# A change to a kernel

A Trainium2 kernel in raw Bass. Each change is traced through the code before it is run; then its result is given, and at the end why.

## The inputs

The reference program's inputs, by name, type and shape:

~~~text
L0_attn_x: float32 [16, 256, 128]
L0_attn_a_log: float32 [128, 16]
L0_attn_b: float32 [128, 16]
L0_attn_c: float32 [128, 16]
L0_attn_dt_w: float32 [128, 128]
L0_attn_dt_b: float32 [128]
L0_attn_conv_w: float32 [128, 1, 3]
L0_attn_conv_b: float32 [128]
L0_ffn_ln_g: float32 [128]
L0_ffn_ln_b: float32 [128]
L0_ffn_Wq: float32 [128, 1024]
L0_ffn_Wk: float32 [128, 1024]
L0_ffn_Wv: float32 [128, 1024]
L0_ffn_q_scale: float32 [16, 1, 64]
L0_ffn_k_scale: float32 [16, 1, 64]
L0_ffn_Wo: float32 [1024, 128]
L0_ffn_gate_w: float32 [128, 8]
L0_ffn_gate_b: float32 [8]
L0_ffn_w1: float32 [8, 128, 512]
L0_ffn_b1: float32 [8, 512]
L0_ffn_w2: float32 [8, 512, 128]
L0_ffn_b2: float32 [8, 128]
~~~

## The kernel

This version passes the check below. Parts that the changes do not touch are left out, as marked.

~~~python
from contextlib import ExitStack
import numpy as np
import concourse.bass as bass
from concourse import mybir
from concourse.alu_op_type import AluOpType as ALU
F32 = mybir.dt.float32
F16 = mybir.dt.float16
BF16 = mybir.dt.bfloat16
ACT = mybir.ActivationFunctionType
AX = mybir.AxisListType
NSEQ, SEQ, D = 16, 256, 128
P = 128
T = SEQ // P
H, DH = 16, 64
NP = H // 2
HD = H * DH
NE, FF = 8, 512
FC = FF // P
DS = 16
NJ = 4 * T
NL = NP
VW = DH + 2
WS = 64.0
LN_EPS, L2_EPS = 1e-5, 1e-12
QK_SCALE = 10.0
DT_MIN, DT_MAX = 0.001, 0.1
MASKED = -1e9
LAST = NSEQ - 1
KG = 14
KN = 8
KO, KOA = 19, 2
KE = 9
KC = 5
def build(nc, x, a_log, b, c, dt_w, dt_b, conv_w, conv_b, ln_g, ln_b, Wq, Wk, Wv, q_scale, k_scale,
          Wo, gate_w, gate_b, w1, b1, w2, b2, out):
    ctx = ExitStack()
    with ctx:
        def sb(name, shape, dt=F32):
            return ctx.enter_context(nc.sbuf_tensor(name, shape, dt))
        def sem(name):
            return ctx.enter_context(nc.semaphore(name))
# ... lines 42 to 44 left out
        maskb = sb("maskb", [P, P], BF16)
        sel = sb("sel", [P, 8, P], BF16)
        wh = sb("wh", [P, 3 * HD], F16)
        wl = sb("wl", [P, 3 * HD], F16)
        w1h = sb("w1h", [P, NE * FF], F16)
        w1l = sb("w1l", [P, NE * FF], F16)
        w2s = sb("w2s", [P, NE * FC, D])
        wos = sb("wos", [P, HD // P, D])
        qsr = sb("qsr", [NP, P])
        ksr = sb("ksr", [NP, P])
        wcr = sb("wcr", [NP, P])
        wcol = sb("wcol", [P, NP])
        dtw = sb("dtw", [P, D])
# ... lines 58 to 67 left out
        b2s = sb("b2s", [NE, D])
# ... lines 69 to 108 left out
        OT = sb("OT", [P, NP, SEQ])
# ... lines 110 to 119 left out
        ge = sb("ge", [P, T, NE])
        gs = sb("gs", [P, T])
        grs = sb("grs", [P, T])
        gate = sb("gate", [P, T, P])
        gateT = sb("gateT", [P, SEQ])
        hid = sb("hid", [P, 2, FC, SEQ])
        acc = sb("acc", [P, T, D])
        gate_last = sb("gate_last", [P, T, P])
        acc_last = sb("acc_last", [P, T, D])
        aexp = sb("aexp", [P, DS, SEQ])
        xf = sb("xf", [P, SEQ])
        cv = sb("cv", [P, 2, SEQ])
        th = sb("th", [P, SEQ])
# ... lines 133 to 143 left out
        fin = sb("fin", [P, T, D])
        xres = sb("xres", [P, T, D])
        xb = sb("xb", [P, T, D])
        W1COLS = NE // 2 * FF
        W32 = raw[:, 0:6, :].rearrange("p a n -> p (a n)")
        W132 = hid[:, :, :, :].rearrange("p r c n -> p (r c n)")
        sel32 = P32[:, :, :, :].rearrange("p r a n -> p (r a n)")[:, 0:8 * P].rearrange("p (h k) -> p h k", h=8)
        S2 = ctx.enter_context(nc.psum_tensor("S2", [P, 2, 512], F32))
        O2 = ctx.enter_context(nc.psum_tensor("O2", [P, 2, 512], F32))
        O = [O2[:, n, :] for n in range(2)]
        J = [ctx.enter_context(nc.psum_tensor(f"J{n}", [P, 512], F32)) for n in range(2)]
        U = [ctx.enter_context(nc.psum_tensor(f"U{n}", [P, 512], F32)) for n in range(2)]
        names = """d_small d_cols d_wq d_wk d_wv d_w1 d_w2 d_wo x_loaded xres_loaded fin_free
            const_pool const_vec w_high w_low w1_high w1_low setup_tr setup_vec setup_act
            n_const g_vec g_root g_tr
            qk_ready qk_raw qk_sum n_vec n_act unit t_ready t_hi t_lo v_ready v_done
            m_ready mx_done mt_ready mt_done
            st_ready ex_done sel_done pv_done rr_done on_done ot_ready ot_done
            wo_ready wo_copied o_vec o_root o_act o_tr o_gate o_gT o_b2
            w1_ready gelu_done w2_ready acc_done
            c_vec dt_ready tanh_done a_done scan_done y_done
            y_tr e_vec e_root xb_done xy_done""".split()
        sems = {n: sem(n) for n in names}
        (d_small, d_cols, d_wq, d_wk, d_wv, d_w1, d_w2, d_wo, x_loaded, xres_loaded, fin_free,
         const_pool, const_vec, w_high, w_low, w1_high, w1_low, setup_tr, setup_vec, setup_act,
         n_const, g_vec, g_root, g_tr,
         qk_ready, qk_raw, qk_sum, n_vec, n_act, unit, t_ready, t_hi, t_lo, v_ready, v_done,
         m_ready, mx_done, mt_ready, mt_done,
         st_ready, ex_done, sel_done, pv_done, rr_done, on_done, ot_ready, ot_done,
         wo_ready, wo_copied, o_vec, o_root, o_act, o_tr, o_gate, o_gT, o_b2,
         w1_ready, gelu_done, w2_ready, acc_done,
         c_vec, dt_ready, tanh_done, a_done, scan_done, y_done,
         y_tr, e_vec, e_root, xb_done, xy_done) = (sems[n] for n in names)
        def tiles(ap):
            return ap.rearrange("(t p) d -> p t d", p=P)
        def bodies(prologue, body, tail):
            prologue()
            for i in range(NSEQ):
                body(i, older=i >= 2, old=i >= 1, new=i < LAST, newer=i < LAST - 1)
            tail()
        def from_one(eng, semaphore, value):
            if not isinstance(value, int) or value > 0:
                eng.wait_ge(semaphore, value)
        def chunk(t, kind, half):
            return 4 * half + 2 * t + kind
        def v_bank(s, j):
            return (J if s > 0 else U)[j % 2]
        def max_bank(s, p):
            return O2 if s == 0 and p % 2 == 1 else S2
        def gates_of(s):
            return gate_last if s == LAST else gate
        def sum_of(s):
            return acc_last if s == LAST else acc
        def split_h2(s):
            return (hTh, hTl) if s == LAST else (h2h, h2l)
        def z2_bank(s):
            return J[0][:, 0:SEQ] if s == LAST else U[0][:, 0:SEQ]
        def logits_bank(s):
            return J[0][:, SEQ:SEQ + T * NE] if s == LAST else U[1][:, 0:T * NE]
        def gate_bank(s):
            return J[1] if s == LAST else O[1]
        def y_bank(s):
            return S2[:, 1, 0:SEQ] if s == LAST else U[1][:, 0:SEQ]
        TURN_AT = {0: 0, 1: 2, 3: 4, 4: 6}
        MAX_AT = {1 + p: (p,) for p in range(NP)}
        block = ctx.enter_context(nc.Block())
        @block.sync
        def _(sp):
            def load_x(s):
                if not isinstance(s, int) or s > 0:
                    sp.wait_ge(g_vec, (s - 1) * KG + 10)
                sp.dma_start(xin[:, :, :], tiles(x[s])).then_inc(x_loaded, 16)
            def load_xres(s):
                if not isinstance(s, int) or s > 0:
                    sp.wait_ge(xb_done, s)
                sp.dma_start(xres[:, :, :], tiles(x[s])).then_inc(xres_loaded, 16)
            def store_out(s):
                sp.wait_ge(e_vec, (s + 1) * KE)
                sp.dma_start(tiles(out[s]), fin[:, :, :]).then_inc(fin_free, 16)
            def load_w1(half):
                if half == 1:
                    sp.wait_ge(w1_low, 1)
                e0 = half * NE // 2
                sp.dma_start(W132.rearrange("p (e f) -> p e f", e=NE // 2),
                             w1[e0:e0 + NE // 2].rearrange("e p f -> p e f")).then_inc(d_w1, 16)
            def prologue():
                load_x(0)
                sp.dma_start(W32[:, 0:HD], Wq).then_inc(d_wq, 16)
                sp.dma_start(W32[:, HD:2 * HD], Wk).then_inc(d_wk, 16)
                sp.dma_start(W32[:, 2 * HD:3 * HD], Wv).then_inc(d_wv, 16)
                sp.dma_start(qsr[:, :], q_scale.rearrange("(p a) o d -> p (a o d)", a=2)).then_inc(d_small, 16)
                sp.dma_start(ksr[:, :], k_scale.rearrange("(p a) o d -> p (a o d)", a=2)).then_inc(d_small, 16)
                load_x(1)
                for dst, src in ((al, a_log), (bs, b), (cs, c), (gws, gate_w), (b2s, b2)):
                    sp.dma_start(dst[:, :], src).then_inc(d_small, 16)
                sp.dma_start(grow[:, :], ln_g.partition_broadcast(P)).then_inc(d_small, 16)
                sp.dma_start(brow[:, :], ln_b.partition_broadcast(P)).then_inc(d_small, 16)
                sp.dma_start(gbrow[:, :], gate_b.partition_broadcast(P)).then_inc(d_small, 16)
                sp.dma_start(w2s[:, :, :].rearrange("p (e c) n -> p e c n", e=NE),
                             w2.rearrange("e (c p) n -> p e c n", p=P)).then_inc(d_w2, 16)
                sp.dma_start(wos[:, :, :], Wo.rearrange("(c p) n -> p c n", p=P)).then_inc(d_wo, 16)
                load_xres(0)
                load_w1(0)
            def body(i, older, old, new, newer):
                if newer:
                    load_x(i + 2)
                if not old:
                    load_w1(1)
                if old:
                    load_xres(i)
                if older:
                    store_out(i - 2)
            def tail():
                store_out(LAST - 1)
                store_out(LAST)
                sp.wait_ge(fin_free, 16 * (NSEQ + 1))
            bodies(prologue, body, tail)
        @block.tensor
        def _(pe):
            mm, tr = nc.tensor.matmul, nc.tensor.transpose
            def turn(s):
                pe.wait_ge(g_vec, s * KG + 10)
                if not isinstance(s, int) or s > 0:
                    pe.wait_ge(t_lo, s * NL - 1)
                for t in range(T):
                    tr(J[0][:, t * P:(t + 1) * P], xn[:, t, :], ident[:, :])
                for t in range(T):
                    last = tr(J[0][:, SEQ + t * P:SEQ + (t + 1) * P], z[:, t, :], ident[:, :])
                last.then_inc(g_tr, 1)
            def split(dst, t, w0, ready):
                hi, lo = hTh[:, t * P:(t + 1) * P], hTl[:, t * P:(t + 1) * P]
                mm(dst, hi, wh[:, w0:w0 + 512], start=True, stop=False)
                mm(dst, lo, wh[:, w0:w0 + 512], start=False, stop=False)
                mm(dst, hi, wl[:, w0:w0 + 512], start=False, stop=True).then_inc(ready, 1)
# ... lines 278 to 287 left out
            def project_v(s, j):
                if j >= 2:
                    pe.wait_ge(v_done, s * 2 * T + j - 1)
                elif s > 0:
                    pe.wait_ge(qk_raw, (s + 1) * NJ - 1 + j)
                t, w = divmod(j, 2)
                split(v_bank(s, j)[:, :], t, 2 * HD + w * 512, v_ready)
# ... lines 295 to 310 left out
            def scores_for_max(s, p):
                pe.wait_ge(t_hi, s * NL + 2 * (p // 2) + 2)
                if p == 0:
                    from_one(pe, ex_done, s * NP)
                    from_one(pe, wo_copied, s)
                elif s == 0:
                    from_one(pe, mx_done, 2 * (p - 1))
                else:
                    pe.wait_ge(mx_done, s * 2 * NP + 2 * p)
                bank = max_bank(s, p)
                for t in range(T):
                    for a in range(2):
                        r = slice(a * DH, (a + 1) * DH)
                        mm(bank[:, a, t * P:(2 * t + 1) * P], QTh[r, p, t * P:(t + 1) * P],
                           KTh[r, p, 0:(t + 1) * P], start=True, stop=False, skip_group_check=True)
                for a in range(2):
                    for c0 in (0, 2 * P):
                        last = mm(bank[:, a, c0:c0 + P], identb[:, :], maskb[:, :], start=False, stop=True,
                                  skip_group_check=True)
                last.then_inc(m_ready, 1)
            def turn_max(s, g):
                pe.wait_ge(mx_done, s * 2 * NP + NP * (g + 1))
                if g == 0:
                    if not isinstance(s, int) or s < LAST:
                        pe.wait_ge(g_vec, (s + 1) * KG + 12)
                    else:
                        pe.wait_ge(t_lo, (s + 1) * NL - 1)
                else:
                    pe.wait_ge(tanh_done, s + 1)
                for t in range(T):
                    last = tr(J[g][:, t * P:(t + 1) * P],
                              mxn[:, t, g, :], ident[:, :])
                last.then_inc(mt_ready, 1)
# ... lines 344 to 378 left out
            def turn_o(s, p):
                pe.wait_ge(on_done, s * NP + p + 1)
                for t in range(T):
                    last = tr(O[p % 2][:, t * P:(t + 1) * P], On[:, p % 2, t, :], ident[:, :])
                last.then_inc(ot_ready, 1)
# ... lines 384 to 424 left out
            def gated_b2(s):
                pe.wait_ge(o_vec, s * KO + 18)
                for t in range(T):
                    last = mm(gate_bank(s)[:, SEQ + t * P:SEQ + (t + 1) * P], gateT[0:NE, t * P:(t + 1) * P], b2s[:, :],
                              start=True, stop=True)
                last.then_inc(o_b2, 1)
            def expert_up(s, e):
                hi, lo = split_h2(s)
                for q in (2 * e, 2 * e + 1):
                    if q == 0:
                        pe.wait_ge(o_vec, s * KO + 10)
                    elif q == 1:
                        pe.wait_ge(o_vec, s * KO + 11)
                    if q >= 2 or s == LAST:
                        pe.wait_ge(gelu_done, s * NE * FC + 2 * (q - 1))
                    for m in range(2):
                        f = (2 * q + m) * P
                        dst = U[q % 2][:, m * SEQ:(m + 1) * SEQ]
                        mm(dst, w1h[:, f:f + P], hi[:, :], start=True, stop=False)
                        mm(dst, w1h[:, f:f + P], lo[:, :], start=False, stop=False)
                        last = mm(dst, w1l[:, f:f + P], hi[:, :], start=False, stop=True)
                    last.then_inc(w1_ready, 1)
            def expert_down(s, e, weighed):
                pe.wait_ge(gelu_done, s * NE * FC + FC * (e + 1))
                if s == LAST:
                    pe.wait_ge(acc_done, s * NE * T + T * (e - 1))
                elif e == 0:
                    pe.wait_ge(ot_done, weighed - 1)
                elif e == 1:
                    pe.wait_ge(o_vec, (s + 1) * KO)
                else:
                    pe.wait_ge(acc_done, s * NE * T + T * (e - 1))
                for t in range(T):
                    for m in range(FC):
                        last = mm(O[e % 2][:, t * P:(t + 1) * P], hid[:, e % 2, m, t * P:(t + 1) * P],
                                  w2s[:, e * FC + m, :], start=(m == 0), stop=(m == FC - 1))
                last.then_inc(w2_ready, 1)
            def step_sizes(s):
                pe.wait_ge(c_vec, s * KC + 3)
                pe.wait_ge(t_lo, (s + 1) * NL)
                mm(J[1][:, 0:SEQ], dtwT[:, :], xf[:, :], start=True, stop=True).then_inc(dt_ready, 1)
            def prologue():
                pe.wait_ge(const_vec, 3)
# ... lines 468 to 487 left out
                    if n == 3:
                        project_v(0, 2)
                        project_v(0, 3)
                turn(1)
                step_sizes(0)
                turn_max(0, 0)
                pe.wait_ge(d_w2, 16)
                pe.wait_ge(d_wo, 16)
            def body(i, older, old, new, newer):
                for k in range(NP + 2):
                    if k < NP:
                        scores(i, k)
                    if k == 0:
                        turn_max(i, 1)
                    if new and k < NP:
                        project(i + 1, k)
                    if 1 <= k <= NP:
                        weigh(i, k - 1, older)
                    if new and k >= NP:
                        project_v(i + 1, 2 * (k - NP))
                        project_v(i + 1, 2 * (k - NP) + 1)
                    if old and k == 0:
                        turn_y(i - 1)
                    if old and k == 3:
                        turn_z2(i - 1)
                    if old and k == 5:
                        gate_logits(i - 1)
                    if k >= 2:
                        turn_o(i, k - 2)
                    if old and k == 9:
                        expert_up(i - 1, 0)
                for m in range(NE + 2):
                    if new and m in TURN_AT:
                        turn_qk(i + 1, TURN_AT[m])
                        turn_qk(i + 1, TURN_AT[m] + 1)
                    if m == 0:
                        output(i)
                    if old and m == 1:
                        turn_gate(i - 1, (i + 1) * NP)
                    if new:
                        for p in MAX_AT.get(m, ()):
                            scores_for_max(i + 1, p)
                    if old and 1 <= m < NE:
                        expert_up(i - 1, m)
                    if old and m == 1:
                        gated_b2(i - 1)
                    if not new and m == 4:
                        turn_z2(i)
                    if not new and m == 5:
                        gate_logits(i)
                    if not new and m == 8:
                        turn_gate(i, 0)
                        expert_up(i, 0)
                    if new and m == 8:
                        turn_max(i + 1, 0)
                    if old and 1 <= m <= NE:
                        expert_down(i - 1, m - 1, (i + 1) * NP)
                    if not new and m == 8:
                        gated_b2(i)
                    if newer and m == 6:
                        turn(i + 2)
                    if new and m == 7:
                        step_sizes(i + 1)
                    if not old and m == NE + 1:
                        pe.wait_ge(w1_low, 2)
            def tail():
                for e in range(1, NE + 1):
                    if e < NE:
                        expert_up(LAST, e)
                    expert_down(LAST, e - 1, 0)
                    if e == 2:
                        turn_y(LAST)
            bodies(prologue, body, tail)
        @block.scalar
        def _(act):
            fn = nc.scalar.activation
            def with_exp_and_ln():
                nc.scalar.preload_act_table_set("natural_log_exp_and_others")
            def with_gelu_and_tanh():
                nc.scalar.preload_act_table_set("gelu_apprx_tanh_and_others")
            def inverse_root(semaphore, at, src, ln, dst, eps):
                fn(ln, src, ACT.Ln, bias=eps).then_inc(semaphore, 1)
                act.wait_ge(semaphore, at + 1)
                fn(dst, ln, ACT.Exp, scale=-0.5).then_inc(semaphore, 1)
            def copy_raw(s, j):
                act.wait_ge(qk_ready, s * NJ + j + 1)
                fn(raw[:, j, :], J[j % 2][:, :], ACT.Copy)
                from_one(act, qk_sum, s * NJ + j - 1)
                fn(sq[:, j % 2, :], J[j % 2][:, :], ACT.Square).then_inc(qk_raw, 1)
            def norm_qk(s, half):
                h = slice(half * NJ * 4, (half + 1) * NJ * 4)
                act.wait_ge(qk_sum, s * NJ + (half + 1) * NJ // 2)
                inverse_root(n_act, s * 4 + half * 2, ssq[:, h], nln[:, h], ny[:, h], eps_l2[:, :])
# ... lines 581 to 587 left out
            def high(s, n):
                quarter, kind = divmod(n, 2)
                act.wait_ge(t_ready, s * NL + n + 1)
                p = 2 * quarter
                if kind == 0:
                    fn(QTh[:, p, :], J[n % 2][:, 0:SEQ], ACT.Copy, scale=wcol[:, p:p + 1])
                    fn(QTh[:, p + 1, :], J[n % 2][:, SEQ:2 * SEQ], ACT.Copy, scale=wcol[:, p + 1:p + 2]
                       ).then_inc(t_hi, 1)
                else:
                    fn(KTh[:, p:p + 2, :].rearrange("p a q -> p (a q)"), J[n % 2][:, :], ACT.Copy).then_inc(t_hi, 1)
            def copy_max(s, g):
                act.wait_ge(mt_ready, 2 * s + g + 1)
                fn(mT[:, g, :], J[g][:, 0:SEQ], ACT.Copy).then_inc(mt_done, 1)
            def split_w1(half):
                act.wait_ge(d_w1, 16 * (half + 1))
                fn(w1h[:, half * W1COLS:(half + 1) * W1COLS], W132, ACT.Copy, scale=WS).then_inc(w1_high, 1)
            def copy_output(s):
                act.wait_ge(wo_ready, s + 1)
                from_one(act, o_tr, s)
                fn(z2[:, :, :].rearrange("p t d -> p (t d)"), S2[:, 0, 0:SEQ], ACT.Copy).then_inc(wo_copied, 1)
            def gate_exps(s):
                act.wait_ge(o_vec, s * KO + 14)
                for t in range(T):
                    fn(ge[:, t, :], gl[:, t, :], ACT.Exp, accum_out=gs[:, t:t + 1]).then_inc(o_act, 1)
            def exps(s, p):
                act.wait_ge(st_ready, s * NP + p + 1)
                from_one(act, pv_done, s * NP + p - 2)
                fn(P32[:, p % 3, :, 0:SEQ + P], S2[:, :, 0:SEQ + P], ACT.Exp).then_inc(ex_done, 1)
            def copy_ot(s, p):
                act.wait_ge(ot_ready, s * NP + p + 1)
                if p == 0:
                    from_one(act, wo_ready, s)
                fn(OT[:, p, :], O[p % 2][:, 0:SEQ], ACT.Copy).then_inc(ot_done, 1)
            def decay(s, d):
                if d == 0:
                    act.wait_ge(c_vec, s * KC + 5)
                fn(aexp[:, d, :], dt[:, :], ACT.Exp, scale=negA[:, d:d + 1]).then_inc(a_done, 1)
            def step_tanh(s):
                act.wait_ge(dt_ready, s + 1)
                fn(th[:, :], J[1][:, 0:SEQ], ACT.Tanh, bias=half_dtb[:, :], scale=0.5
                   ).then_inc(tanh_done, 1)
            def gelus(s, e):
                for q in (2 * e, 2 * e + 1):
                    act.wait_ge(w1_ready, s * NE * 2 + q + 1)
                    if q % 2 == 0 and e >= 2:
                        act.wait_ge(w2_ready, s * NE + e - 1)
                    for m in range(2):
                        f = 2 * q + m
                        fn(hid[:, e % 2, f % FC, :], U[q % 2][:, m * SEQ:(m + 1) * SEQ],
                           ACT.Gelu_apprx_tanh, bias=b1c[:, f:f + 1], scale=1.0 / WS).then_inc(gelu_done, 1)
            def prologue():
                for n, src in enumerate((ln_g, ln_b, dt_b, conv_b)):
# ... lines 640 to 645 left out
                act.wait_ge(d_wq, 16)
                fn(wh[:, 0:HD], W32[:, 0:HD], ACT.Copy, scale=WS).then_inc(w_high, 1)
                act.wait_ge(d_wk, 16)
                fn(wh[:, HD:2 * HD], W32[:, HD:2 * HD], ACT.Copy, scale=WS).then_inc(w_high, 1)
                act.wait_ge(d_wv, 16)
                fn(wh[:, 2 * HD:3 * HD], W32[:, 2 * HD:3 * HD], ACT.Copy, scale=WS).then_inc(w_high, 1)
# ... lines 652 to 678 left out
            def body(i, older, old, new, newer):
                for k in range(NP + 2):
                    if k >= 3 and k != NP:
                        copy_ot(i, k - 3)
                    if k < NP:
                        exps(i, k)
                    if k == 0:
                        copy_max(i, 1)
                    if new and 1 <= k <= NP:
                        copy_raw(i + 1, k - 1)
                    if k == NP - 1:
                        copy_ot(i, NP - 3)
                    if k < NP:
                        decay(i, 2 * k)
                        decay(i, 2 * k + 1)
                    if new and k == 5:
                        norm_qk(i + 1, 0)
                    if new and k >= 8:
                        copy_v(i + 1, 2 * k - 16)
                        copy_v(i + 1, 2 * k - 15)
                    if old and k == 7:
                        gate_exps(i - 1)
                copy_ot(i, NP - 1)
                if new:
                    norm_qk(i + 1, 1)
                    high(i + 1, 0)
                    high(i + 1, 1)
                with_gelu_and_tanh()
                for m in range(NE + 2):
                    if not old and m in (2, 6):
                        split_w1(m // 4)
                    if old and m == 0:
                        gelus(i - 1, m)
                    if m == 0:
                        copy_output(i)
                    if not new and m == 6:
                        with_exp_and_ln()
                        gate_exps(i)
                        with_gelu_and_tanh()
                    if new and m > 0 and m in TURN_AT:
                        high(i + 1, TURN_AT[m])
                        high(i + 1, TURN_AT[m] + 1)
                    if old and 1 <= m < NE:
                        gelus(i - 1, m)
                    if new and m == 8:
                        step_tanh(i + 1)
                if new:
                    with_exp_and_ln()
                    copy_max(i + 1, 0)
            def tail():
                for e in range(NE):
                    gelus(LAST, e)
            bodies(prologue, body, tail)
        @block.gpsimd
        def _(pool):
            def root_g(s):
                pool.wait_ge(g_vec, s * KG + 6)
                nc.gpsimd.tensor_tensor(gr[:, :, :].rearrange("p a t -> p (a t)"), gve[:, :, :].rearrange(
                    "p a t -> p (a t)"), minus_half[:, :], ALU.pow).then_inc(g_root, 1)
            def root_o(s):
                pool.wait_ge(o_vec, s * KO + 5)
                nc.gpsimd.tensor_tensor(orr[:, :], ove[:, :], minus_half[:, 0:T], ALU.pow).then_inc(o_root, 1)
            def root_e(s):
                pool.wait_ge(e_vec, s * KE + 5)
                nc.gpsimd.tensor_tensor(er[:, :], eve[:, :], minus_half[:, 0:T], ALU.pow).then_inc(e_root, 1)
            def units(s, half, n):
                kind, t = divmod(n, 2)
                pool.wait_ge(n_vec, s * KN + (half + 1) * KN // 2)
                j = chunk(t, kind, half)
                group = raw[:, j, :].rearrange("p (h d) -> p h d", d=DH)
                nc.gpsimd.tensor_tensor(
                    group, group, nr[:, j * 8:(j + 1) * 8].unsqueeze(2).broadcast_to([P, 8, DH]),
                    ALU.mult).then_inc(unit, 1)
            def select(s, p):
                pool.wait_ge(ex_done, s * NP + p + 1)
                diagonal = P32[:, p % 3, :, :].rearrange("p a (n q) -> p (a n) q", q=SEQ)[:, :, 0:P]
                nc.gpsimd.affine_select(out=diagonal, in_=diagonal, compare_op=ALU.is_ge, fill=0.0, base=0,
                                        pattern=[[0, 4], [1, P]], channel_multiplier=-1
                                        ).then_inc(sel_done, 1)
            def x_bias(s):
                pool.wait_ge(xres_loaded, 16 * (s + 1))
                from_one(pool, xy_done, s)
                nc.gpsimd.tensor_tensor(xb[:, :, :], xres[:, :, :],
                                        brow[:, :].unsqueeze(1).broadcast_to([P, T, D]), ALU.add
                                        ).then_inc(xb_done, 1)
            def prologue():
                nc.gpsimd.memset(minus_half[:, :], -0.5).then_inc(n_const, 1)
                nc.gpsimd.memset(ident[:, :], 0.0).then_inc(const_pool, 1)
                nc.gpsimd.memset(mask[:, :], 0.0).then_inc(const_pool, 1)
                nc.gpsimd.memset(sel32, 0.0).then_inc(const_pool, 1)
                pool.wait_ge(const_pool, 2)
                nc.gpsimd.affine_select(out=ident[:, :], in_=ident[:, :], compare_op=ALU.not_equal, fill=1.0,
                                        base=0, pattern=[[-1, P]], channel_multiplier=1
                                        ).then_inc(const_pool, 1)
                nc.gpsimd.affine_select(out=mask[:, :], in_=mask[:, :], compare_op=ALU.is_ge, fill=MASKED,
                                        base=0, pattern=[[-1, P]], channel_multiplier=1
                                        ).then_inc(const_pool, 1)
                pool.wait_ge(const_pool, 3)
                nc.gpsimd.affine_select(out=sel32, in_=sel32, compare_op=ALU.not_equal, fill=1.0,
                                        base=0, pattern=[[-1, 8], [0, P]], channel_multiplier=1
                                        ).then_inc(const_pool, 1)
                pool.wait_ge(const_pool, 6)
                nc.gpsimd.affine_select(out=sel32, in_=sel32, compare_op=ALU.not_equal, fill=1.0,
                                        base=-DH, pattern=[[-1, 8], [0, P]], channel_multiplier=1
                                        ).then_inc(const_pool, 1)
                pool.wait_ge(n_const, 1)
                root_g(0)
                root_g(1)
            def body(i, older, old, new, newer):
                for k in range(NP + 1):
                    if old and k == 0:
                        root_o(i - 1)
                    if k < NP:
                        select(i, k)
                    if older and k == 0:
                        root_e(i - 2)
                    if old and k == 0:
                        x_bias(i - 1)
                    if newer and k == 4:
                        root_g(i + 2)
                    if new and k in (6, 7):
                        units(i + 1, 0, 2 * k - 12)
                        units(i + 1, 0, 2 * k - 11)
                if new:
                    for n in range(4):
                        units(i + 1, 1, n)
            def tail():
                x_bias(LAST)
                root_o(LAST)
                root_e(LAST - 1)
                root_e(LAST)
            bodies(prologue, body, tail)
        @block.vector
        def _(dve):
            V = nc.vector
            def stats(semaphore, src, st6):
                for t in range(T):
                    V.bn_stats(st6[:, t, :], src(t)).then_inc(semaphore, 1)
            def aggregate(semaphore, done, st6, mv):
                dve.wait_ge(semaphore, done)
                V.memset(pad[:, :], 0.0)
                for t in range(T):
                    V.bn_aggr(mv[:, t, :], st6[:, t, :]).then_inc(semaphore, 1)
            def normalise(semaphore, done, dst, src, mv, r):
                dve.wait_ge(semaphore, done)
                for t in range(T):
                    V.tensor_scalar(dst[:, t, :], src(t), mv[:, t, 0:1], r[:, t:t + 1],
                                    ALU.subtract, ALU.mult).then_inc(semaphore, 1)
            def g_step(s, n):
                at = s * KG
# ... lines 829 to 854 left out
            def qk_sums(s, j):
                dve.wait_ge(qk_raw, s * NJ + j + 1)
                V.tensor_reduce(ssq[:, j * 8:(j + 1) * 8], sq[:, j % 2, :].rearrange("p (h d) -> p h d", d=DH),
                                AX.X, ALU.add).then_inc(qk_sum, 1)
# ... lines 859 to 876 left out
            def units(s, half, n):
                kind, t = divmod(n, 2)
                dve.wait_ge(n_vec, s * KN + (half + 1) * KN // 2)
                j = chunk(t, kind, half)
                group = raw[:, j, :].rearrange("p (h d) -> p h d", d=DH)
                V.tensor_tensor(group, group, nr[:, j * 8:(j + 1) * 8].unsqueeze(2).broadcast_to([P, 8, DH]),
                                ALU.mult).then_inc(unit, 1)
# ... lines 884 to 913 left out
            def o_step(s, n):
                at = s * KO
                src = lambda t: z2[:, t, :]
                if n == 0:
                    dve.wait_ge(wo_copied, s + 1)
                    stats(o_vec, src, ost)
                elif n == 1:
                    aggregate(o_vec, at + 2, ost, omv)
                elif n == 2:
                    dve.wait_ge(o_vec, at + 4)
                    V.tensor_scalar(ove[:, :], omv[:, :, 1], LN_EPS, None, ALU.add).then_inc(o_vec, 1)
                elif n == 5:
                    dve.wait_ge(o_root, s + 1)
                    normalise(o_vec, at + 5, z2, src, omv, orr)
                elif n == 6:
                    dve.wait_ge(o_tr, s + 1)
                    V.tensor_scalar(h2T[:, :], z2_bank(s), lng, lnb, ALU.mult, ALU.add
                                    ).then_inc(o_vec, 1)
                elif n == 7:
                    dve.wait_ge(o_vec, at + 8)
                    V.tensor_copy(split_h2(s)[0][:, :], h2T[:, :]).then_inc(o_vec, 1)
                elif n == 8:
                    dve.wait_ge(o_vec, at + 9)
                    V.tensor_tensor(split_h2(s)[1][:, :], h2T[:, :], split_h2(s)[0][:, :], ALU.subtract).then_inc(o_vec, 1)
                elif n == 9:
                    dve.wait_ge(o_gate, s + 1)
                    V.tensor_tensor(gl[:, :, :], logits_bank(s).rearrange("p (t e) -> p t e", t=T),
                                    gbrow[:, :].unsqueeze(1).broadcast_to([P, T, NE]), ALU.add
                                    ).then_inc(o_vec, 1)
                elif n == 10:
                    dve.wait_ge(o_vec, at + 11)
                    V.tensor_reduce(gm[:, :], gl[:, :, :], AX.X, ALU.max).then_inc(o_vec, 1)
                elif n == 11:
                    dve.wait_ge(o_vec, at + 12)
                    for t in range(T):
                        V.tensor_scalar(gl[:, t, :], gl[:, t, :], gm[:, t:t + 1], None, ALU.subtract
                                        ).then_inc(o_vec, 1)
                elif n == 12:
                    dve.wait_ge(o_act, (s + 1) * KOA)
                    V.reciprocal(grs[:, :], gs[:, :]).then_inc(o_vec, 1)
                elif n == 13:
                    dve.wait_ge(o_vec, at + 15)
                    for t in range(T):
                        V.tensor_scalar(gates_of(s)[:, t, 0:NE], ge[:, t, :], grs[:, t:t + 1], None, ALU.mult
                                        ).then_inc(o_vec, 1)
                elif n == 14:
                    dve.wait_ge(o_gT, s + 1)
                    V.tensor_copy(gateT[:, :], gate_bank(s)[:, 0:SEQ]).then_inc(o_vec, 1)
                else:
                    dve.wait_ge(o_b2, s + 1)
                    V.tensor_copy(sum_of(s)[:, :, :].rearrange("p t d -> p (t d)"), gate_bank(s)[:, SEQ:2 * SEQ]
                                  ).then_inc(o_vec, 1)
            def add_expert(s, e):
                dve.wait_ge(w2_ready, s * NE + e + 1)
                for t in range(T):
                    if e > 0:
                        dve.wait_ge(acc_done, s * NE * T + (e - 1) * T + t + 1)
                    elif t == 0:
                        dve.wait_ge(o_vec, (s + 1) * KO)
                    V.scalar_tensor_tensor(sum_of(s)[:, t, :], O[e % 2][:, t * P:(t + 1) * P],
                                           gates_of(s)[:, t, e:e + 1], sum_of(s)[:, t, :], ALU.mult, ALU.add
                                           ).then_inc(acc_done, 1)
            def convolve(s, n):
                if n == 0:
                    V.tensor_scalar(cv[:, 0, :], xnT[:, 1:SEQ + 1], cols[:, 5:6], cb, ALU.mult, ALU.add
                                    ).then_inc(c_vec, 1)
                else:
                    dve.wait_ge(c_vec, s * KC + n)
                    V.scalar_tensor_tensor((cv[:, 1, :], xf[:, :])[n - 1], xnT[:, 2 * n - 2:2 * n - 2 + SEQ],
                                           cols[:, 2 * n + 2:2 * n + 3], cv[:, n - 1, :], ALU.mult, ALU.add
                                           ).then_inc(c_vec, 1)
            def step_inputs(s, n):
# ... lines 986 to 990 left out
                else:
                    dve.wait_ge(c_vec, s * KC + 4)
                    V.tensor_tensor(u[:, :], dt[:, :], xf[:, :], ALU.mult).then_inc(c_vec, 1)
            def scan(s, d):
                dve.wait_ge(a_done, s * DS + d + 1)
# ... lines 996 to 1009 left out
            def e_step(s, n):
                at = s * KE
                if n == 0:
                    dve.wait_ge(acc_done, (s + 1) * NE * T)
                    stats(e_vec, lambda t: sum_of(s)[:, t, :], est)
                elif n == 1:
                    aggregate(e_vec, at + 2, est, emv)
                elif n == 2:
                    dve.wait_ge(e_vec, at + 4)
                    V.tensor_scalar(eve[:, :], emv[:, :, 1], LN_EPS, None, ALU.add).then_inc(e_vec, 1)
                elif n == 5:
                    dve.wait_ge(e_root, s + 1)
                    normalise(e_vec, at + 5, e1, lambda t: sum_of(s)[:, t, :], emv, er)
                elif n == 6:
                    dve.wait_ge(e_vec, at + 7)
                    V.tensor_tensor(e2[:, :, :], e1[:, :, :],
                                    grow[:, :].unsqueeze(1).broadcast_to([P, T, D]), ALU.mult
                                    ).then_inc(e_vec, 1)
                else:
                    dve.wait_ge(e_vec, at + 8)
                    dve.wait_ge(fin_free, 16 * (s + 1))
                    dve.wait_ge(xy_done, s + 1)
                    V.tensor_tensor(fin[:, :, :], e2[:, :, :], xy[:, :, :], ALU.add).then_inc(e_vec, 1)
            def add_y(s):
                dve.wait_ge(xb_done, s + 1)
                dve.wait_ge(y_tr, s + 1)
                from_one(dve, e_vec, s * KE)
                V.tensor_tensor(xy[:, :, :].rearrange("p t d -> p (t d)"), y_bank(s),
                                xb[:, :, :].rearrange("p t d -> p (t d)"), ALU.add).then_inc(xy_done, 1)
            def prologue():
# ... lines 1040 to 1053 left out
                for n in range(3):
# ... lines 1055 to 1059 left out
                    V.scalar_tensor_tensor(wl[:, n * HD:(n + 1) * HD], W32[:, n * HD:(n + 1) * HD], WS,
                                           wh[:, n * HD:(n + 1) * HD], ALU.mult, ALU.subtract).then_inc(w_low, 1)
                dve.wait_ge(d_small, 16 * 10)
                V.scalar_tensor_tensor(wcr[:, :], qsr[:, :], QK_SCALE, ksr[:, :], ALU.mult, ALU.mult
                                       ).then_inc(setup_vec, 1)
                V.tensor_scalar(half_dtb[:, :], dtb, 0.5, None, ALU.mult)
                V.tensor_tensor(bc[:, :], bs[:, :], cs[:, :], ALU.mult)
                for j in range(NJ):
                    qk_sums(0, j)
                    if j < 3:
                        g_step(1, j)
                    if j == 3:
                        dve.wait_ge(setup_tr, 1)
                        V.tensor_copy(dtwT[:, :], U[1][:, 0:D])
                        V.tensor_copy(wcol[:, :], U[1][:, D + NE * FC:D + NE * FC + NP])
                        V.tensor_copy(b1c[:, :], U[1][:, D:D + NE * FC]).then_inc(setup_vec, 1)
                        norm_step(0, 0, 0)
                    if j == 4:
# ... lines 1078 to 1080 left out
                    if j == 5:
                        dve.wait_ge(setup_vec, 3)
                        V.tensor_scalar(negA[:, :], spt[:, 3, :], -1.0, None, ALU.mult).then_inc(setup_vec, 1)
                    if j == 6:
                        for n in range(1, 4):
# ... lines 1086 to 1107 left out
            def split_w1(half):
                dve.wait_ge(w1_high, half + 1)
                V.scalar_tensor_tensor(w1l[:, half * W1COLS:(half + 1) * W1COLS], W132, WS,
                                       w1h[:, half * W1COLS:(half + 1) * W1COLS], ALU.mult, ALU.subtract
                                       ).then_inc(w1_low, 1)
            E_AT = {0: (0, 1, 2), 2: (5, 6), 3: (7,)}
            G_AT = {0: (0, 1), 3: (2,)}
            O_AT = {1: (5,), 4: (6, 7), 5: (8,), 6: (9, 10, 11), 8: (12, 13)}
            O_LAST_AT = {2: (0, 1, 2), 3: (5,), 4: (6, 7, 8), 5: (9, 10, 11), 7: (12, 13), 8: (14,), 9: (15,)}
            SCAN_AT = {1: 0, 3: 1, 5: 2, 6: 3, 8: 4, 9: 5}
# ... lines 1118 to 1196 left out
                        o_step(i, 2)
                    if not new:
                        for n in O_LAST_AT.get(m, ()):
                            o_step(i, n)
            def tail():
                E_TAIL = {0: (0, 1, 2), 1: (5, 6), 2: (7,)}
                for e in range(NE):
                    for n in E_TAIL.get(e, ()):
                        e_step(LAST - 1, n)
                    add_expert(LAST, e)
                    if e == 2:
                        add_y(LAST)
                for n in (0, 1, 2, 5, 6, 7):
                    e_step(LAST, n)
            bodies(prologue, body, tail)
_INS = ['x', 'a_log', 'b', 'c', 'dt_w', 'dt_b', 'conv_w', 'conv_b']
_FFN = ['ln_g', 'ln_b', 'Wq', 'Wk', 'Wv', 'q_scale', 'k_scale', 'Wo', 'gate_w', 'gate_b', 'w1', 'b1', 'w2', 'b2']
def kernel(**inputs):
# ... lines 1215 to 1218 left out
    for name in [f"L0_attn_{n}" for n in _INS] + [f"L0_ffn_{n}" for n in _FFN]:
        a = np.ascontiguousarray(inputs[name])
        arrays[f"in_{name}"] = a
        args.append(nc.dram_tensor(f"in_{name}", a.shape, mybir.dt.from_np(a.dtype), kind="ExternalInput").ap())
    shape = inputs["L0_attn_x"].shape
    args.append(nc.dram_tensor("out_dram", shape, F32, kind="ExternalOutput").ap())
# ... lines 1225 to 1228 left out
~~~

## The check

Each version is built for the chip and then run in the instruction-level simulator with its race detector on. The run must end, and the outputs must be finite and agree with the reference within bounds. A version can fail by a data race, a semaphore race, a deadlock, NaN or inf, wrong values, a read of memory that it has not written, or a refusal by the build. The simulator fills memory that was never written with NaN and refuses most reads of bytes that still belong to an earlier tile.

## Change 1, to the kernel above

~~~diff
--- before.py
+++ after.py
@@ -48,7 +48,8 @@
         wl = sb("wl", [P, 3 * HD], F16)
         w1h = sb("w1h", [P, NE * FF], F16)
         w1l = sb("w1l", [P, NE * FF], F16)
-        w2s = sb("w2s", [P, NE * FC, D])
+        w2h = sb("w2h", [P, NE * FC, D], F16)
+        w2l = sb("w2l", [P, NE * FC, D], F16)
         wos = sb("wos", [P, HD // P, D])
         qsr = sb("qsr", [NP, P])
         ksr = sb("ksr", [NP, P])
@@ -123,6 +124,8 @@
         gate = sb("gate", [P, T, P])
         gateT = sb("gateT", [P, SEQ])
         hid = sb("hid", [P, 2, FC, SEQ])
+        hidh = sb("hidh", [P, 2, FC, SEQ], F16)
+        hidl = sb("hidl", [P, 2, FC, SEQ], F16)
         acc = sb("acc", [P, T, D])
         gate_last = sb("gate_last", [P, T, P])
         acc_last = sb("acc_last", [P, T, D])
@@ -147,6 +150,7 @@
         W1COLS = NE // 2 * FF
         W32 = raw[:, 0:6, :].rearrange("p a n -> p (a n)")
         W132 = hid[:, :, :, :].rearrange("p r c n -> p (r c n)")
+        W232 = aexp[:, :, :].rearrange("p d n -> p (d n)")
         sel32 = P32[:, :, :, :].rearrange("p r a n -> p (r a n)")[:, 0:8 * P].rearrange("p (h k) -> p h k", h=8)
         S2 = ctx.enter_context(nc.psum_tensor("S2", [P, 2, 512], F32))
         O2 = ctx.enter_context(nc.psum_tensor("O2", [P, 2, 512], F32))
@@ -160,7 +164,7 @@
             m_ready mx_done mt_ready mt_done
             st_ready ex_done sel_done pv_done rr_done on_done ot_ready ot_done
             wo_ready wo_copied o_vec o_root o_act o_tr o_gate o_gT o_b2
-            w1_ready gelu_done w2_ready acc_done
+            w1_ready gelu_done hid_high hid_low w2_ready acc_done w2_split
             c_vec dt_ready tanh_done a_done scan_done y_done
             y_tr e_vec e_root xb_done xy_done""".split()
         sems = {n: sem(n) for n in names}
@@ -171,7 +175,7 @@
          m_ready, mx_done, mt_ready, mt_done,
          st_ready, ex_done, sel_done, pv_done, rr_done, on_done, ot_ready, ot_done,
          wo_ready, wo_copied, o_vec, o_root, o_act, o_tr, o_gate, o_gT, o_b2,
-         w1_ready, gelu_done, w2_ready, acc_done,
+         w1_ready, gelu_done, hid_high, hid_low, w2_ready, acc_done, w2_split,
          c_vec, dt_ready, tanh_done, a_done, scan_done, y_done,
          y_tr, e_vec, e_root, xb_done, xy_done) = (sems[n] for n in names)
         def tiles(ap):
@@ -239,7 +243,7 @@
                 sp.dma_start(grow[:, :], ln_g.partition_broadcast(P)).then_inc(d_small, 16)
                 sp.dma_start(brow[:, :], ln_b.partition_broadcast(P)).then_inc(d_small, 16)
                 sp.dma_start(gbrow[:, :], gate_b.partition_broadcast(P)).then_inc(d_small, 16)
-                sp.dma_start(w2s[:, :, :].rearrange("p (e c) n -> p e c n", e=NE),
+                sp.dma_start(W232.rearrange("p (e c n) -> p e c n", e=NE, c=FC),
                              w2.rearrange("e (c p) n -> p e c n", p=P)).then_inc(d_w2, 16)
                 sp.dma_start(wos[:, :, :], Wo.rearrange("(c p) n -> p c n", p=P)).then_inc(d_wo, 16)
                 load_xres(0)
@@ -445,7 +449,7 @@
                         last = mm(dst, w1l[:, f:f + P], hi[:, :], start=False, stop=True)
                     last.then_inc(w1_ready, 1)
             def expert_down(s, e, weighed):
-                pe.wait_ge(gelu_done, s * NE * FC + FC * (e + 1))
+                pe.wait_ge(hid_low, s * NE * 2 + 2 * (e + 1))
                 if s == LAST:
                     pe.wait_ge(acc_done, s * NE * T + T * (e - 1))
                 elif e == 0:
@@ -456,8 +460,11 @@
                     pe.wait_ge(acc_done, s * NE * T + T * (e - 1))
                 for t in range(T):
                     for m in range(FC):
-                        last = mm(O[e % 2][:, t * P:(t + 1) * P], hid[:, e % 2, m, t * P:(t + 1) * P],
-                                  w2s[:, e * FC + m, :], start=(m == 0), stop=(m == FC - 1))
+                        dst = O[e % 2][:, t * P:(t + 1) * P]
+                        hi, lo = hidh[:, e % 2, m, t * P:(t + 1) * P], hidl[:, e % 2, m, t * P:(t + 1) * P]
+                        mm(dst, hi, w2h[:, e * FC + m, :], start=(m == 0), stop=False)
+                        mm(dst, hi, w2l[:, e * FC + m, :], start=False, stop=False)
+                        last = mm(dst, lo, w2h[:, e * FC + m, :], start=False, stop=(m == FC - 1))
                 last.then_inc(w2_ready, 1)
             def step_sizes(s):
                 pe.wait_ge(c_vec, s * KC + 3)
@@ -491,7 +498,7 @@
                 turn(1)
                 step_sizes(0)
                 turn_max(0, 0)
-                pe.wait_ge(d_w2, 16)
+                pe.wait_ge(w2_split, 3)
                 pe.wait_ge(d_wo, 16)
             def body(i, older, old, new, newer):
                 for k in range(NP + 2):
@@ -527,8 +534,8 @@
                     if new:
                         for p in MAX_AT.get(m, ()):
                             scores_for_max(i + 1, p)
-                    if old and 1 <= m < NE:
-                        expert_up(i - 1, m)
+                    if old and m + 1 < NE:
+                        expert_up(i - 1, m + 1)
                     if old and m == 1:
                         gated_b2(i - 1)
                     if not new and m == 4:
@@ -621,6 +628,8 @@
             def decay(s, d):
                 if d == 0:
                     act.wait_ge(c_vec, s * KC + 5)
+                if s == 0 and d == 0:
+                    act.wait_ge(w2_split, 3)
                 fn(aexp[:, d, :], dt[:, :], ACT.Exp, scale=negA[:, d:d + 1]).then_inc(a_done, 1)
             def step_tanh(s):
                 act.wait_ge(dt_ready, s + 1)
@@ -629,8 +638,7 @@
             def gelus(s, e):
                 for q in (2 * e, 2 * e + 1):
                     act.wait_ge(w1_ready, s * NE * 2 + q + 1)
-                    if q % 2 == 0 and e >= 2:
-                        act.wait_ge(w2_ready, s * NE + e - 1)
+                    from_one(act, hid_low, s * NE * 2 + q - 3)
                     for m in range(2):
                         f = 2 * q + m
                         fn(hid[:, e % 2, f % FC, :], U[q % 2][:, m * SEQ:(m + 1) * SEQ],
@@ -715,11 +723,11 @@
                         with_exp_and_ln()
                         gate_exps(i)
                         with_gelu_and_tanh()
+                    if old and 1 <= m < NE:
+                        gelus(i - 1, m)
                     if new and m > 0 and m in TURN_AT:
                         high(i + 1, TURN_AT[m])
                         high(i + 1, TURN_AT[m] + 1)
-                    if old and 1 <= m < NE:
-                        gelus(i - 1, m)
                     if new and m == 8:
                         step_tanh(i + 1)
                 if new:
@@ -755,6 +763,26 @@
                 nc.gpsimd.affine_select(out=diagonal, in_=diagonal, compare_op=ALU.is_ge, fill=0.0, base=0,
                                         pattern=[[0, 4], [1, P]], channel_multiplier=-1
                                         ).then_inc(sel_done, 1)
+            def split_w2():
+                pool.wait_ge(d_w2, 16)
+                nc.gpsimd.tensor_scalar(W232, W232, WS, None, ALU.mult).then_inc(w2_split, 1)
+                pool.wait_ge(w2_split, 1)
+                nc.gpsimd.tensor_copy(w2h[:, :, :].rearrange("p c n -> p (c n)"), W232).then_inc(w2_split, 1)
+                pool.wait_ge(w2_split, 2)
+                nc.gpsimd.tensor_tensor(w2l[:, :, :].rearrange("p c n -> p (c n)"), W232,
+                                        w2h[:, :, :].rearrange("p c n -> p (c n)"), ALU.subtract
+                                        ).then_inc(w2_split, 1)
+            def hidden_high(s, q):
+                e, r = divmod(q, 2)
+                pool.wait_ge(gelu_done, s * NE * FC + 2 * (q + 1))
+                from_one(pool, w2_ready, s * NE + e - 1)
+                nc.gpsimd.tensor_copy(hidh[:, e % 2, 2 * r:2 * r + 2, :], hid[:, e % 2, 2 * r:2 * r + 2, :]
+                                      ).then_inc(hid_high, 1)
+            def hidden_low(s, q):
+                e, r = divmod(q, 2)
+                pool.wait_ge(hid_high, s * NE * 2 + q + 1)
+                nc.gpsimd.tensor_tensor(hidl[:, e % 2, 2 * r:2 * r + 2, :], hid[:, e % 2, 2 * r:2 * r + 2, :],
+                                        hidh[:, e % 2, 2 * r:2 * r + 2, :], ALU.subtract).then_inc(hid_low, 1)
             def x_bias(s):
                 pool.wait_ge(xres_loaded, 16 * (s + 1))
                 from_one(pool, xy_done, s)
@@ -784,6 +812,7 @@
                 pool.wait_ge(n_const, 1)
                 root_g(0)
                 root_g(1)
+                split_w2()
             def body(i, older, old, new, newer):
                 for k in range(NP + 1):
                     if old and k == 0:
@@ -799,13 +828,20 @@
                     if new and k in (6, 7):
                         units(i + 1, 0, 2 * k - 12)
                         units(i + 1, 0, 2 * k - 11)
-                if new:
-                    for n in range(4):
-                        units(i + 1, 1, n)
+                for e in range(NE):
+                    if old:
+                        for q in (2 * e, 2 * e + 1):
+                            hidden_high(i - 1, q)
+                            hidden_low(i - 1, q)
+                    if new and e < 2:
+                        units(i + 1, 1, 2 * e)
+                        units(i + 1, 1, 2 * e + 1)
             def tail():
                 x_bias(LAST)
                 root_o(LAST)
                 root_e(LAST - 1)
+                for q in range(2 * NE):
+                    hidden_low(LAST, q)
                 root_e(LAST)
             bodies(prologue, body, tail)
         @block.vector
@@ -954,8 +990,8 @@
                 elif n == 13:
                     dve.wait_ge(o_vec, at + 15)
                     for t in range(T):
-                        V.tensor_scalar(gates_of(s)[:, t, 0:NE], ge[:, t, :], grs[:, t:t + 1], None, ALU.mult
-                                        ).then_inc(o_vec, 1)
+                        V.tensor_scalar(gates_of(s)[:, t, 0:NE], ge[:, t, :], grs[:, t:t + 1], 1.0 / WS,
+                                        ALU.mult, ALU.mult).then_inc(o_vec, 1)
                 elif n == 14:
                     dve.wait_ge(o_gT, s + 1)
                     V.tensor_copy(gateT[:, :], gate_bank(s)[:, 0:SEQ]).then_inc(o_vec, 1)
@@ -973,6 +1009,12 @@
                     V.scalar_tensor_tensor(sum_of(s)[:, t, :], O[e % 2][:, t * P:(t + 1) * P],
                                            gates_of(s)[:, t, e:e + 1], sum_of(s)[:, t, :], ALU.mult, ALU.add
                                            ).then_inc(acc_done, 1)
+            def hidden_high(s, q):
+                e, r = divmod(q, 2)
+                dve.wait_ge(gelu_done, s * NE * FC + 2 * (q + 1))
+                dve.wait_ge(w2_ready, s * NE + e - 1)
+                V.tensor_copy(hidh[:, e % 2, 2 * r:2 * r + 2, :], hid[:, e % 2, 2 * r:2 * r + 2, :]
+                              ).then_inc(hid_high, 1)
             def convolve(s, n):
                 if n == 0:
                     V.tensor_scalar(cv[:, 0, :], xnT[:, 1:SEQ + 1], cols[:, 5:6], cb, ALU.mult, ALU.add
@@ -1064,6 +1106,7 @@
                                        ).then_inc(setup_vec, 1)
                 V.tensor_scalar(half_dtb[:, :], dtb, 0.5, None, ALU.mult)
                 V.tensor_tensor(bc[:, :], bs[:, :], cs[:, :], ALU.mult)
+                V.tensor_scalar(b2s[:, :], b2s[:, :], WS, None, ALU.mult)
                 for j in range(NJ):
                     qk_sums(0, j)
                     if j < 3:
@@ -1200,7 +1243,12 @@
                             o_step(i, n)
             def tail():
                 E_TAIL = {0: (0, 1, 2), 1: (5, 6), 2: (7,)}
+                hidden_high(LAST, 0)
+                hidden_high(LAST, 1)
                 for e in range(NE):
+                    if e + 1 < NE:
+                        hidden_high(LAST, 2 * e + 2)
+                        hidden_high(LAST, 2 * e + 3)
                     for n in E_TAIL.get(e, ()):
                         e_step(LAST - 1, n)
                     add_expert(LAST, e)
~~~

### Trace

1. Hunks in order.
 - `w2s` (fp32) becomes `w2h`, `w2l` (fp16). `hidh`, `hidl` are new (fp16, [P,2,4,256]).
 - `W232` is a view of `aexp`, all 16*256 = 4096 columns.
 - New semaphores: `hid_high`, `hid_low`, `w2_split`.
 - The w2 DMA goes to `W232`.
 - `expert_down` waits `hid_low` and issues three matmuls per m into O[e%2].
 - The PE prologue waits `w2_split` 3. `expert_up(i-1, m+1)` is one trip earlier.
 - ACT: `decay(0,0)` waits `w2_split`; `gelus` waits `hid_low`; `gelus` comes before `high`.
 - Pool: `split_w2`, `hidden_high`, `hidden_low`, placed in prologue, body and tail.
 - DVE: gates carry 1/WS, `b2s` carries WS, and `hidden_high` runs in the tail.

2. Space: `w2h` + `w2l` = 16 KiB, the same as `w2s`. `hidh` + `hidl` add 8 KiB per partition. The total cannot be formed, because many `sb` lines are left out.

3. Who writes `W232` before it is read? The DMA does, with `d_w2` 16. Pool's `split_w2` waits for it, then scales, copies and subtracts, each step behind `w2_split` 1 and 2. That self-wait matches the Trainium skill's GPSIMD reference, which says that consecutive Pool instructions are no barrier between cores. `aexp` is first overwritten by `decay(0,0)`, after `act.wait_ge(w2_split, 3)`. PE reads `w2h` after the same count. This closes, and SBUF operands are legal for Pool.

4. Scale: O holds WS*h@w2 and the gates hold g/WS, so the product is right. `gateT` also carries 1/WS, and `V.tensor_scalar(b2s..., WS...)` restores it. That line comes after `d_small` 160, which is 2+5+3 = 10 DMAs. PE reads `b2s` only after `o_vec` 18 of sequence 0, a far later DVE increment. Values are consistent.

5. `hid` slot reuse: gelu q writes the place of q-4 and waits `hid_low` s*16+q-3. For q=4 that is one low of this sequence, that of q=0; for s=1, q=0 it is 13, that of (0,12). Correct. `hidh` reuse: expert e waits `w2_ready` s*8+e-1, so e-2 is finished. `hidl` follows its high. Correct. The accumulation group over m has `start` only at m=0 and `stop` only on the last of three; the t=0 group closes before t=1 opens. Correct.

6. U banks: `expert_up` q waits `gelu_done` s*32+2(q-1), which covers q-2. One trip earlier, at m=0, `expert_up(i-1,1)` needs gelus(i-1,0), which ACT issues at its m=0 first. ACT's `high(i+1,0..1)` before that depends on `turn_qk(i+1,0..1)`, issued before `output(i)`. No cycle appears.

7. Middle trip, i=5, s=4. PE at m=3 runs `turn_qk(6,4)` and `(6,5)`, which use half-1 units (inferred; that function is left out). Pool issues these after hidden q0..q3 of s=4. Hidden q2, q3 need gelus(4,1), whose `expert_up` was at PE m=0, and `w2_ready` 32, already met. So the units arrive. At m=4, gelus(4,4) needs `hid_low` 64+5, i.e. hidden q=4, needing `w2_ready` 33 = down(4,0), from PE m=1. ACT puts `high(6,4)` at m=3 behind gelus(4,3), which needs `hid_low` 64+4; that closes too. A steady body flows.

8. The last body, i=15: `new` is false. Pool's k loop ends, then `for e in range(NE)` with `old` true issues hidden q0..q15 for s=14. Only after all of them does the Pool tail begin: `x_bias(LAST)`, then `root_o(LAST)`. Before the change, a body with `new` false had nothing on Pool after the k loop, so `root_o(15)` could run beside the m loops. Who needs `root_o(15)`, and when?

9. DVE in body 15 runs `O_LAST_AT`: m=2 does steps 0, 1, 2 and m=3 does step 5. Step 5 is `dve.wait_ge(o_root, s + 1)` = 16. The increments of `o_root` come from `root_o(i-1)` in bodies 1..15, giving 15 (s=0..14). The sixteenth is only in the Pool tail. So DVE stops at m=3 until Pool has finished hidden(14,15).

10. Can Pool finish hidden(14,·) while DVE stands there? For q=14 (e=7) it waits `w2_ready` 14*8+6 = 118, so down(14,5). `expert_down(14,5)` sits at PE m=6 and waits `acc_done` 14*16+2*4 = 232, which is `add_expert(14,3)` on DVE. That add waits `w2_ready` 116, i.e. down(14,3), which PE issues at m=4.

11. PE side at m=4: `expert_up(14,5)`, then `turn_z2(15)`, then `expert_down(14,3)`. `turn_z2` is left out, but DVE step 6 takes its result as normalised z2, so it should wait for step 5's `o_vec` increments. Then PE stops before down(14,3), `w2_ready` stays at 115, and Pool's q=10 (needs 112+4 = 116) never passes.

12. Does the ring hold if `turn_z2` did not wait? DVE would have to issue `add_expert(14,3)` before its m=3 step 5. The DVE body is left out, so its place for that add is unseen. In that case down(14,3) at PE m=4 would have to precede DVE's m=3 step 5. With PE gated by normalised z2 the ring closes even so: DVE step 5 → Pool `root_o(15)` → Pool hidden(14,10) → PE down(14,3) → PE `turn_z2(15)` → DVE step 5. No line lets Pool skip ahead, since its stream is in program order.

13. Remaining places. Tail: DVE `hidden_high(15,q)` paired with Pool `hidden_low(15,q)` spans two engines incrementing or waiting on `hid_high`. DVE's tail comes after the body's adds for s=14, probably beyond `hid_low` 240; this lies after the ring anyway. Races in earlier bodies were not found in steps 5 to 7.

14. Weighing: values, slots and prologue look sound through body 14. In the last body `root_o(LAST)` is queued behind work that depends on its own result, on every schedule. A hang is forecast in sequence 15. The remaining doubt is the unseen DVE order, the wait in `turn_z2`, and the 8 KiB growth.

Verdict before the run: it deadlocks (chance of passing: 6 in 100).

### Result

The version deadlocked.

~~~text
DeadlockException: Deadlock detected!
simulate(): machine quiescent with 12 timeline(s) still parked — deadlock:
  Core 0: DVE waits for PL, PL waits for PE, PE waits for DVE.
  Core 0: DVE is stuck at I-23308 (EventSemaphore, just before kernel.py:861): o_root (Sem150) is 15 and must be >= 16. PL I-17840 (TensorTensor, kernel.py:748) would add 1, but comes 19 instructions after I-17808, where PL is stuck.
  Core 0: PL is stuck at I-17808 (TensorCopy, kernel.py:779): w2_ready (Sem160) is 115 and must be >= 116. PE I-12207 (Matmult, kernel.py:467) would add 1, but comes 27 instructions after I-12179, where PE is stuck; 12 more instructions would add to it.
  Core 0: PE is stuck at I-12179 (EventSemaphore, just before kernel.py:410): o_vec (Sem149) is 290 and must be >= 292. DVE I-23309 (TensorScalarPtr, kernel.py:861) would add 1, but comes 1 instruction after I-23308, where DVE is stuck; 13 more instructions would add to it.
  Core 0: SP is stuck at I-161 (DMACopy, kernel.py:226): e_vec (Sem170) is 126 
~~~

## Trying a fix

Steps 8 to 12 found it: DVE wants `o_root` 16, Pool stands at `w2_ready` 116, PE at `o_vec` 292 in `turn_z2(15)`. `root_o(LAST)` must leave the tail; after e=2 it still follows the highs and lows that `add_expert(14, 2)` and earlier adds could need.

~~~diff
--- before.py
+++ after.py
@@ -837,7 +837,8 @@
                         units(i + 1, 1, 2 * e)
                         units(i + 1, 1, 2 * e + 1)
+                    if not new and e == 2:
+                        root_o(LAST)
             def tail():
                 x_bias(LAST)
-                root_o(LAST)
                 root_e(LAST - 1)
                 for q in range(2 * NE):
~~~

`root_o(15)` needs `o_vec` 290, which the message shows reached. The hidden work now before it needs no more than `w2_ready` 113, so DVE gets `o_root` 16 and PE passes `turn_z2(15)`. Increment counts and space stay the same. The tail was never reached; there `root_e(14)` precedes the lows, and DVE needs only highs q0 to q3 first, which wait for `hid_low` up to 240. Unseen DVE order and later races are the remaining risk. Chance of passing: 85 in 100.

The patched version passed the check.

The run confirms that the moved `root_o(LAST)` cures the ring and that the tail now ends; it was not run on a chip. The change stays whole, but Pool's hidden q6 to q15 now follow `o_vec` 290. After e=3 is another, untested place, since Pool had passed q7. In "which wait for `hid_low` up to 240", the highs wait for `gelu_done` and `w2_ready`; their gelus make that wait. "The tail was never reached" holds for Pool, DVE and PE, but not for SP: `store_out(13)` needs only the `e_vec` 126 that the message shows, so SP already stood at `store_out(14)` in its tail. The e=2 margin guesses at DVE's left-out order.

## Why change 1 failed

The rule comes from the code: each engine takes its stream in program order, so an instruction queued behind work that needs its result cannot rescue it. In the original kernel the tail's `root_o(LAST)` followed the k loop with only `x_bias(LAST)` between.

A chip would likely hang too (not run): the hang page of the Trainium skill names unsatisfiable semaphore waits as a cause.

The trace in hindsight. The forecast was right; steps 8 to 11 decided it, and they hold.

The wait inside `turn_z2`, a left-out function, was an inference in step 11 ("it should wait for step 5's `o_vec` increments"); the result bears it out, so step 12's alternative falls away. The unseen DVE body also proved no escape, and since the version was simulated the 8 KiB growth fits. Step 7's half-1 units and step 13's "probably beyond `hid_low` 240" rested on left-out lines; the patched version ran through the tail and no race was reported there.

To carry over. When per-iteration work that waits on other engines is added to an in-order engine, walk the last iteration too: an instruction left in the tail now queues behind that work, and its consumer may stand ahead of what the work waits for.
